# A change to a kernel

A Trainium2 kernel in Tile. Each change is traced through the code before it is run; then its result is given, and at the end why.

## The inputs

From the reference program:

~~~python
kernel_name = 'mk_recurrent_d1_jaxref_r4_6749d9'
~~~

The reference program's inputs, by name, type and shape:

~~~text
L0_attn_x: float32 [8, 512, 512]
L0_attn_Wq: float32 [512, 512]
L0_attn_bq: float32 [512]
L0_attn_Wk: float32 [512, 512]
L0_attn_bk: float32 [512]
L0_attn_Wv: float32 [512, 512]
L0_attn_bv: float32 [512]
L0_attn_Wo: float32 [512, 512]
L0_attn_bo: float32 [512]
L0_ffn_SU_ug: float32 [512]
L0_ffn_SU_dp: float32 [2048]
L0_ffn_Wscale_ug: float32 [4096]
L0_ffn_Wscale_dp: float32 [512]
L0_ffn_W_up: float32 [2048, 512]
L0_ffn_W_gate: float32 [2048, 512]
L0_ffn_W_down: float32 [512, 2048]
~~~

## The kernel

This version passes the check below.

~~~python
from contextlib import ExitStack, contextmanager
import concourse.bass as bass
import concourse.tile as tile
from concourse import mybir
from concourse.masks import make_identity
from concourse._compat import with_exitstack
F32 = mybir.dt.float32
AF = mybir.ActivationFunctionType
ALU = mybir.AluOpType
PSUM = bass.MemoryType.PSUM
DRAM = bass.MemoryType.DRAM
P1, P2, P7, P3, P4, P5, P6 = range(7)
@with_exitstack
def kernel_body(
    ctx: ExitStack,
    tc: tile.TileContext,
    x: bass.AP,
    wq_t: bass.AP,
    wk_t: bass.AP,
    wv_t: bass.AP,
    wo_t: bass.AP,
    wup_t: bass.AP,
    wgate_t: bass.AP,
    wdown_t: bass.AP,
    cols: bass.AP,
    bo: bass.AP,
    wscale_dp: bass.AP,
    out: bass.AP,
):
    nc = tc.nc
    P = 128
    B, L, D = x.shape
    FF = wup_t.shape[1]
    KD = D // P
    NT = L // P
    NF = FF // P
    NG = NF // 2
    NU = NG // 2
    H = L // 2
    EPS = 1e-5
    QSCALE = 32 ** -0.5
    const = ctx.enter_context(tc.tile_pool(name="const", bufs=1))
    xop = ctx.enter_context(tc.tile_pool(name="xop", bufs=1))
    hop = ctx.enter_context(tc.tile_pool(name="hop", bufs=2))
    wpool = ctx.enter_context(tc.tile_pool(name="wpool", bufs=4))
    xin = ctx.enter_context(tc.tile_pool(name="xin", bufs=1))
    t8 = ctx.enter_context(tc.tile_pool(name="t8", bufs=6))
    snap = ctx.enter_context(tc.tile_pool(name="snap", bufs=6))
    small = ctx.enter_context(tc.tile_pool(name="small", bufs=2))
    ps = ctx.enter_context(tc.tile_pool(name="ps", bufs=2, space=PSUM))
    dram = ctx.enter_context(tc.tile_pool(name="dram", bufs=1, space=DRAM))
    @contextmanager
    def background(behind=150):
        at = tc.cur_priority
        tc.cur_priority = at + behind
        yield
        tc.cur_priority = at
    urgent, idle = [], []
    def later(us, fn, *args, soon=False):
        (urgent if soon else idle).append((us, fn, args))
    def pace(ins, us):
        while us > 0 and (urgent or idle):
            t, fn, args = (urgent or idle).pop(0)
            with tc.issue_after(ins.ins):
                fn(*args)
            us -= t
    def catch_up():
        while urgent or idle:
            _, fn, args = (urgent or idle).pop(0)
            fn(*args)
    cols_sb = const.tile([P, cols.shape[1]], F32, tag="cols", name="cols_sb")
    offs = {}
    at = 0
    for name, n in (
        ("bq", KD), ("bk", KD), ("bv", KD), ("su_ug", KD),
        ("su_dp", NF), ("w_up", NF), ("w_gate", NF),
    ):
        offs[name] = at
        at += n
    def col(name, i, n=1):
        return cols_sb[:, offs[name] + i : offs[name] + i + n]
    bo_r = const.tile([P, D], F32, tag="bo_r", name="bo_r")
    ident = const.tile([P, P], F32, tag="ident", name="ident")
    had = const.tile([P, P], F32, tag="had", name="had")
    ones = const.tile([P, 1], F32, tag="ones", name="ones")
    su_ug = const.tile([P, KD], F32, tag="su_ug", name="su_ug")
    su_dp = const.tile([P, NF], F32, tag="su_dp", name="su_dp")
    def load_x(b, t=None, parts=1):
        if t is None:
            t = xin.tile([P, 3, 7, P], F32, tag="x", name=f"x_{b}")
            t = t.rearrange("p c s e -> p (c s e)")[:, : NT * D].rearrange("p (n d) -> p n d", n=NT)
        n = NT // parts
        for i in range(0, NT, n):
            nc.sync.dma_start(
                t[:, i : i + n], x[b, i * P : (i + n) * P, :].rearrange("(n p) d -> p n d", p=P)
            )
        return t
    def layernorm(b, xt, parts=1):
        n = NT // parts
        for i in range(0, NT, n):
            mv = small.tile([P, n, 2], F32, tag="mv", name=f"mv_{b}_{i}")
            for t in range(n):
                st = small.tile([P, 6], F32, tag="st", name=f"st_{b}_{i}_{t}")
                nc.vector.bn_stats(st, xt[:, i + t, :])
                nc.vector.bn_aggr(mv[:, t, :], st)
            rstd = small.tile([P, n], F32, tag="rstd", name=f"rstd_{b}_{i}")
            nc.vector.tensor_scalar(rstd, mv[:, :, 1], EPS, None, ALU.add)
            nc.scalar.activation(rstd, rstd, AF.Sqrt)
            nc.vector.reciprocal(rstd, rstd)
            for t in range(n):
                nc.vector.tensor_scalar(
                    xt[:, i + t, :], xt[:, i + t, :], mv[:, t, 0:1], rstd[:, t : t + 1],
                    ALU.subtract, ALU.mult,
                )
    def first_layernorms(xs):
        mv, rs = (
            snap.tile([P, L], F32, tag="s", name=n)[:, : 4 * NT].rearrange("p (t i) -> p t i", i=2)
            for n in ("mv_first", "rs_first")
        )
        then = []
        def pinned(ins):
            tc.keep_in_program_order(ins)
        for i in range(2 * NT + 1):
            if i < 2 * NT:
                x, r = xs[i // NT][:, i % NT, :], rs[:, i, 0:1]
                st = small.tile([P, 6], F32, tag="st", name=f"st_first_{i}")
                pinned(nc.vector.bn_stats(st, x))
                pinned(nc.vector.bn_aggr(mv[:, i, :], st))
                pinned(nc.vector.tensor_scalar(r, mv[:, i, 1:2], EPS, None, ALU.add))
                nc.scalar.activation(r, r, AF.Sqrt)
            if i:
                x, m, r = xs[(i - 1) // NT][:, (i - 1) % NT, :], mv[:, i - 1, 0:1], rs[:, i - 1, 0:1]
                n = rs[:, i - 1, 1:2]
                pinned(nc.vector.reciprocal(r, r))
                if i <= NT:
                    pinned(nc.vector.scalar_tensor_tensor(n, m, -1.0, r, ALU.mult, ALU.mult))
                    nc.scalar.activation(x, x, AF.Identity, bias=n, scale=r)
                else:
                    pinned(nc.vector.tensor_scalar(x, x, m, r, ALU.subtract, ALU.mult))
    def normalized(b):
        xt = load_x(b)
        d = dram.tile([L, D], F32, tag=f"d_x_{b}", name=f"d_x_{b}")
        kept[f"x_{b}"] = d
        def store():
            nc.sync.dma_start(d.rearrange("(n p) d -> p n d", p=P), xt)
        if b > 3:
            layernorm(b, xt)
            store()
            return
        mv = small.tile([P, NT, 2], F32, tag="mv", name=f"mv_{b}")
        rstd = small.tile([P, NT], F32, tag="rstd", name=f"rstd_{b}")
        def stats(t):
            st = small.tile([P, 6], F32, tag="st", name=f"st_{b}_{t}")
            nc.vector.bn_stats(st, xt[:, t, :])
            nc.vector.bn_aggr(mv[:, t, :], st)
        def root():
            nc.vector.tensor_scalar(rstd, mv[:, :, 1], EPS, None, ALU.add)
            nc.scalar.activation(rstd, rstd, AF.Sqrt)
        def scaled(t):
            if t == 0:
                nc.vector.reciprocal(rstd, rstd)
            nc.vector.tensor_scalar(
                xt[:, t, :], xt[:, t, :], mv[:, t, 0:1], rstd[:, t : t + 1], ALU.subtract, ALU.mult
            )
        def start():
            for t in range(NT):
                later(0.8, stats, t)
            later(0.3, root)
            for t in range(NT):
                later(0.6, scaled, t)
            later(0.0, store)
        at(12, start)
    def squares(b):
        if b % 2:
            z = t8.tile([P, KD, L], F32, tag="t", name=f"z_{b}")
        else:
            z = xin.tile([P, 3, 7, P], F32, tag="x", name=f"z_{b}")
            z = z.rearrange("p c s e -> p (c s e)")[:, : KD * L].rearrange("p (c t) -> p c t", c=KD)
        d = kept[f"x_{b}"].rearrange("(i t) (c j f) -> j t c i f", t=32, j=4, f=32)
        for j in range(4):
            nc.sync.dma_start(z[32 * j : 32 * j + 32].rearrange("p c (i f) -> p c i f", f=32), d[j])
        return z
    def next_tokens(b, xo):
        za, z = squares(b), squares(b + 1)
        def turned(place, z, h):
            for j in range(2):
                later(0.7, nc.vector.transpose, xo[:, place, j : j + 3 : 2, :], z[:, 2 * h + j])
        def less(o, a, b):
            later(1.2, nc.vector.tensor_tensor, xo[:, o, 0:4], xo[:, a, 0:4], xo[:, b, 0:4], ALU.subtract)
        turned(P1, za, 0)
        turned(P2, za, 1)
        def rest():
            turned(P7, z, 0)
            turned(P3, z, 1)
            less(P5, P7, P1)
            less(P6, P3, P5)
            less(P7, P3, P7)
            less(P4, P2, P6)
        at(10, rest)
    def transposed(b, xt, xo):
        s = b % 2
        for t in range(NT):
            pt = ps.tile([P, KD, P], F32, tag="t", name=f"pt_{b}_{t}")
            for c in range(KD):
                nc.tensor.transpose(pt[:, c, :], xt[:, t, c * P : (c + 1) * P], ident)
            q = 2 * (t // 2)
            o = xo[:, :, q : q + 2, t % 2 * P : t % 2 * P + P]
            if s == 0:
                nc.scalar.copy(o[:, P1 : P2 + 1], pt.rearrange("p (h j) t -> p h j t", h=2))
            else:
                b12, b22 = pt[:, 0:2], pt[:, 2:4]
                nc.scalar.copy(o[:, P3], b22)
                nc.vector.tensor_tensor(o[:, P5], b12, o[:, P1], ALU.subtract)
                nc.vector.tensor_tensor(o[:, P6], b22, o[:, P5], ALU.subtract)
                nc.vector.tensor_tensor(o[:, P7], o[:, P3], b12, ALU.subtract)
        if s == 1:
            o = xo[:, :, 0:4]
            nc.vector.tensor_tensor(o[:, P4], o[:, P2], o[:, P6], ALU.subtract)
    def inner_tokens(xo):
        for o, a, b in ((P5, P7, P1), (P6, P3, P5), (P4, P2, P6)):
            later(2.0, nc.vector.tensor_tensor, xo[:, :, o], xo[:, :, a], xo[:, :, b], ALU.subtract)
    def inner_t3(xo, factors):
        for i in factors:
            nc.vector.tensor_tensor(xo[:, i, P7], xo[:, i, P3], xo[:, i, P7], ALU.subtract)
    def encode_tokens(eng, o):
        eng.tensor_tensor(o[..., P5, :], o[..., P7, :], o[..., P1, :], ALU.subtract)
        eng.tensor_tensor(o[..., P6, :], o[..., P3, :], o[..., P5, :], ALU.subtract)
        eng.tensor_tensor(o[..., P4, :], o[..., P2, :], o[..., P6, :], ALU.subtract)
        eng.tensor_tensor(o[..., P7, :], o[..., P3, :], o[..., P7, :], ALU.subtract)
    def encode_weights(eng, w):
        w = w.rearrange("p j s e -> p s j e") if len(w.shape) == 4 else w
        eng.tensor_tensor(w[:, P5], w[:, P7], w[:, P4], ALU.add)
        eng.tensor_tensor(w[:, P6], w[:, P5], w[:, P1], ALU.subtract)
        eng.tensor_tensor(w[:, P3], w[:, P2], w[:, P6], ALU.subtract)
        eng.tensor_tensor(w[:, P7], w[:, P1], w[:, P7], ALU.subtract)
    kept = {}
    inner = {}
    def new_w(name):
        return wpool.tile([P, 2, 7, P], F32, tag="w", name=f"w_{name}")
    def keep_w(name, w):
        d = dram.tile([P, 2 * 7 * P], F32, tag=f"d_{name}", name=f"d_{name}")
        nc.sync.dma_start(d, w.rearrange("p j s e -> p (j s e)"))
        kept[name] = d
        return w
    def stream_w(name):
        w = new_w("%s_%s" % (name[0], name[1] if type(name[1]) is int else "%d_%d" % name[1]))
        if name[0] == "gu":
            u, i = name[1]
            nc.sync.dma_start(w, inner[u][:, i])
        elif name[0] == "down":
            h, i = name[1]
            while wd_made[h] < 4:
                assert urgent or idle
                _, fn, args = (urgent or idle).pop(0)
                fn(*args)
            w = by_factor(w, 4)
            nc.sync.dma_start(w, wd[h][:, i])
        else:
            nc.sync.dma_start(flat(w), kept["%s_%d" % name])
            if name[0] == "o":
                w = by_factor(w)
        return w
    def raw_w(name, src, n0, dn, step, c0, dc):
        w = new_w(name)
        for a in range(2):
            tiles = src[:, c0 + a * dc : c0 + a * dc + P].rearrange("(n p) e -> p n e", p=P)
            for b in range(2):
                n = n0 + b * dn
                place = (P1, P2, P7, P4)[2 * a + b]
                nc.sync.dma_start(w[:, :, place, :], tiles[:, n : n + step + 1 : step])
        return w
    def flat(w):
        return w.rearrange("p j s e -> p (j s e)")
    def by_factor(w, n=1):
        w = flat(w) if len(w.shape) == 4 else w
        w = w[:, : 7 * n * 2 * P] if n == 1 else w[:, : n * 2 * P]
        return w.rearrange("p (s e) -> p s e", e=2 * P)
    def rows_w(w, src, n0, dn):
        for a in range(2):
            for b in range(2):
                n = n0 + b * dn
                nc.sync.dma_start(
                    w[:, (P1, P2, P7, P4)[2 * a + b]], src[n * P : (n + 1) * P, a * 2 * P : (a + 1) * 2 * P]
                )
    wd_made = [0, 0]
    wd = [dram.tile([P, 7, 4, 2 * P], F32, tag=f"d_down_{h}", name=f"d_down_{h}") for h in range(2)]
    def down_w(u, j):
        t = t8.tile([P, 2, 7, P], F32, tag="t", name=f"wd_{u}_{j}")
        w = by_factor(t)
        rows_w(w, wd_f, u + NU * j, NG)
        def encode():
            for o, a, b, op in (
                (P5, P7, P4, ALU.add), (P6, P5, P1, ALU.subtract), (P3, P2, P6, ALU.subtract), (P7, P1, P7, ALU.subtract)
            ):
                later(0.5, nc.vector.tensor_tensor, w[:, o], w[:, a], w[:, b], op)
            later(0.0, store)
        def store():
            nc.sync.dma_start(wd[u // 2][:, :, 2 * (u % 2) + j], w)
            wd_made[u // 2] += 1
        at(8, encode)
    def inner_w(m, u, w0, w1):
        if u not in inner:
            inner[u] = dram.tile([P, 7, 2, 7, P], F32, tag=f"d_gu_{u}", name=f"d_gu_{u}")
        d = inner[u][:, :, ("gate", "up").index(m)]
        def store(c, t):
            nc.sync.dma_start(d[:, :, c, :], t)
        store(P1, w0[:, 0])
        store(P2, w0[:, 1])
        store(P4, w1[:, 1])
        t = xin.tile([P, 3, 7, P], F32, tag="x", name=f"s_{m}_{u}")
        def made(c, i, a, b, op):
            nc.vector.tensor_tensor(t[:, i], a, b, op)
            store(c, t[:, i])
        later(1.0, made, P5, 0, w1[:, 0], w1[:, 1], ALU.add, soon=True)
        later(1.0, made, P6, 1, t[:, 0], w0[:, 0], ALU.subtract, soon=True)
        later(1.0, made, P3, 2, w0[:, 1], t[:, 1], ALU.subtract, soon=True)
        later(1.0, made, P7, 0, w0[:, 0], w1[:, 0], ALU.subtract, soon=True)
    agenda = []
    now = [0, 0]
    def at(place, fn):
        agenda.append((now[0] + place, now[1], fn))
        now[1] += 1
    def advance(n):
        end = now[0] + n
        while agenda and min(agenda)[0] < end:
            step = min(agenda, key=lambda e: e[:2])
            agenda.remove(step)
            now[0] = max(now[0], step[0])
            step[2]()
        now[0] = end
    def drain():
        advance(max([0] + [e[0] + 1 - now[0] for e in agenda]))
    def bank(tag, name, n):
        return ps.tile([P, n, L // n], F32, tag=tag, bufs={"px": 3, "py": 1, "pz": 2, "t": 2}[tag], name=f"{tag}_{name}")
    def group(name, ws, rhs, dst, then, bias=(None, None)):
        n = len(ws)
        u = n
        def product(p, i, first):
            for k in range(n):
                r = rhs(k, i)
                nc.tensor.matmul(
                    p.rearrange("p a t -> p (a t)") if len(r.shape) == 2 else p, ws[k][:, i, :], r,
                    start=(first and k == 0), stop=(k == n - 1), skip_group_check=True,
                )
        def snapshot(what, i):
            s = snap.tile([P, L], F32, tag="s", name=f"{what}_{name}")
            b = bias[min(i, 1)]
            p = px.rearrange("p a t -> p (a t)")
            if b is None:
                nc.scalar.copy(s, p)
            else:
                nc.scalar.activation(s, p, AF.Identity, bias=b)
            return s
        def output(i, s, p):
            pace(nc.vector.tensor_tensor(dst[i], s, p.rearrange("p a t -> p (a t)"), ALU.add), 1.7)
        px, py, pz = (bank(t, name, 2) for t in ("px", "py", "pz"))
        sums = {}
        def p1():
            product(px, P1, True)
            sums["a"] = snapshot("sa", 0)
        def p2():
            product(py, P2, True)
            output(0, sums["a"], py)
        def p6():
            product(px, P6, False)
            sums["b"] = snapshot("sb", 1)
        def p7():
            product(pz, P7, True)
        def p5():
            product(px, P5, False)
            sums["c"] = snapshot("sc", 2)
            output(2, sums["c"], pz)
        def p3():
            product(px, P3, False)
        def p4():
            product(pz, P4, False)
            output(1, sums["b"], pz)
            then(px.rearrange("p a t -> p (a t)"))
        at(0, p1)
        at(u, p2)
        at(3 * u, p6)
        at(5 * u, p7)
        at(6 * u, p5)
        at(9 * u, p3)
        at(11 * u, p4)
        advance(7 * u)
        between()
    def token_groups(name, n, tok, wts, dst, add=None, early=None, done=None, last=None):
        px, py, pz = {}, {}, {}
        sums, ws = {}, {}
        def product(p, i, g, first, ks=None, cs=range(2)):
            if i not in ws:
                ws[i] = wts(i)
            for k in ks or range(n):
                t = tok(k, i)
                for c in cs:
                    nc.tensor.matmul(
                        p[:, c], t[:, (2 * g + c) * P : (2 * g + c + 1) * P], ws[i](k),
                        start=(first and k == 0 and c == cs[0]), stop=(k == n - 1), skip_group_check=True,
                    )
        def read(what, o, a, s, g):
            if o is None:
                o = snap.tile([P, 2, 2 * P], F32, tag="s", name=f"{what}_{name}_{g}")
            if add is None:
                nc.scalar.copy(o, px[g])
            else:
                pace(nc.vector.tensor_tensor(o, px[g], add(a, s, g), ALU.add), 1.3)
            return o
        def output(o, p, a, s, g):
            pace(nc.vector.tensor_tensor(dst(a, s, g), o, p, ALU.add), 1.0)
            if done:
                done(a, s, g)
        def p1(g, ks=None):
            if g not in px:
                px[g] = bank("px", f"{name}_{g}", 2)
            product(px[g], P1, g, True, ks)
            if ks is None or n - 1 in ks:
                sums["a", g] = read("sa", None, 0, 0, g)
        def p7(g, ks=None):
            if g not in pz:
                pz[g] = bank("pz", f"{name}_{g}", 2)
            if g == 1 and last:
                if "t" not in pz:
                    pz["t"] = bank("t", name, 2)
                product(pz[g], P7, g, True, ks, cs=(0,))
                product(pz["t"], P7, g, True, ks, cs=(1,))
            else:
                product(pz[g], P7, g, True, ks)
        def p2(g):
            py[g] = bank("py", f"{name}_{g}", 2)
            product(py[g], P2, g, True)
            output(sums["a", g], py[g], 0, 0, g)
        def p6(g):
            product(px[g], P6, g, False)
            sums["b", g] = read("sb", None, 1, 0, g)
        def p5(g):
            product(px[g], P5, g, False)
            s = read("sc", None, 1, 1, g)
            if g == 0 or not last:
                output(s, pz[g], 1, 1, g)
                return
            for c in range(2):
                nc.vector.tensor_tensor(dst(1, 1, g)[:, c], s[:, c], pz[g if c == 0 else "t"][:, c], ALU.add)
            done(1, 1, g)
        def p3(g):
            product(px[g], P3, g, False)
            read("", dst(0, 1, g), 0, 1, g)
            if done:
                done(0, 1, g)
        def p4(g):
            if g == 0 or not last:
                product(pz[g], P4, g, False)
                output(sums["b", g], pz[g], 1, 0, g)
                return
            for c in range(2):
                p = pz[g if c == 0 else "t"]
                product(p, P4, g, False, cs=(c,))
                nc.vector.tensor_tensor(dst(1, 0, g)[:, c], sums["b", g][:, c], p[:, c], ALU.add)
                last(c)
        steps = [(p, g) for p in (p1, p7) for g in range(2)]
        place = 0
        if early:
            a, b = range(early), range(early, n)
            for p, g in steps:
                at(place, lambda p=p, g=g: p(g, a))
                place += early
            place = max([place] + [e[0] - now[0] for e in agenda])
            for p, g in steps:
                at(place, lambda p=p, g=g: p(g, b))
                place += n - early
            steps = []
        steps += [(p2, 0), (p6, 0), (p2, 1), (p6, 1)]
        steps += [(p, g) for p in (p5, p3, p4) for g in range(2)]
        for p, g in steps:
            at(place, lambda p=p, g=g: p(g))
            place += n
        advance(place)
        between()
    def block_product(name, w, x, out, add, done):
        px, py, pz = (bank(t, name, 2) for t in ("px", "py", "pz"))
        sums = {}
        def product(p, i, first):
            for lane in range(2):
                nc.tensor.matmul(
                    p[:, lane], w[:, lane, i, :], x[:, i, :],
                    start=(first and lane == 0), stop=True, skip_group_check=True,
                )
        def read(what, m, q):
            s = snap.tile([P, 2, H], F32, tag="s", name=f"{what}_{name}")
            if add is None:
                nc.scalar.copy(s, px)
            else:
                nc.vector.tensor_tensor(s, px, add[:, m, :, q], ALU.add)
            return s
        def p1():
            product(px, P1, True)
            sums["a"] = read("sa", 0, 0)
        def p2():
            product(py, P2, True)
            nc.vector.tensor_tensor(out[:, 0, :, 0], sums["a"], py, ALU.add)
        def p7():
            product(pz, P7, True)
        def p6():
            product(px, P6, False)
            sums["b"] = read("sb", 1, 0)
        def p5():
            product(px, P5, False)
            sums["c"] = read("sc", 1, 1)
            nc.vector.tensor_tensor(out[:, 1, :, 1], sums["c"], pz, ALU.add)
        def p3():
            product(px, P3, False)
            if add is None:
                nc.scalar.copy(out[:, 0, :, 1], px)
            else:
                nc.vector.tensor_tensor(out[:, 0, :, 1], px, add[:, 0, :, 1], ALU.add)
        def p4():
            product(pz, P4, False)
            nc.vector.tensor_tensor(out[:, 1, :, 0], sums["b"], pz, ALU.add)
            if done:
                done()
        for place, fn in ((0, p1), (2, p2), (3, p7), (4, p6), (8, p5), (12, p3), (13, p4)):
            at(place, fn)
        advance(7)
    def x_rhs(xo):
        return lambda k, i: xo[:, i, k : k + 3 : 2, :]
    def attention(p, xo, co, get_w):
        def project(m, g, then):
            w = get_w(m, g)
            r = t8.tile([P, 2, 2, L], F32, tag="t", name=f"{m}_{p}_{g}")
            b = (col("b" + m, g), col("b" + m, g + 2))
            def whole(px):
                nc.scalar.activation(r[:, 0, 1], px, AF.Identity, bias=b[0])
                then(r)
            group(
                f"{m}_{p}_{g}", [w[:, 0], w[:, 1]], x_rhs(xo),
                (r[:, 0, 0], r[:, 1, 0], r[:, 1, 1]), whole, b,
            )
        def elu_plus_one(r, name):
            neg = t8.tile([P, 2, 2, L], F32, tag="t", name=f"neg_{name}")
            for h in range(2):
                nc.scalar.activation(neg[:, h], r[:, h], AF.Relu, scale=-1.0)
                nc.scalar.activation(neg[:, h], neg[:, h], AF.Exp, scale=-1.0)
                nc.vector.scalar_tensor_tensor(r[:, h], r[:, h], 1.0, neg[:, h], ALU.add, ALU.max)
        def heads(g):
            phi = {}
            def with_k(k):
                phi["k"] = k
                elu_plus_one(k, f"k_{p}_{g}")
            def with_v(v):
                k = phi["k"]
                for h in range(2):
                    nc.gpsimd.tensor_tensor(v[:, h], v[:, h], k[:, h], ALU.mult)
                at(4, lambda: sums(k, v))
            def sums(k, v):
                for h in range(2):
                    for s in range(2):
                        nc.vector.tensor_tensor_scan(
                            k[:, h, s], ones.to_broadcast([P, L]), v[:, h, s], 0.0, ALU.mult, ALU.add
                        )
            def with_q(q):
                k = phi["k"]
                elu_plus_one(q, f"q_{p}_{g}")
                for h in range(2):
                    nc.vector.scalar_tensor_tensor(
                        co[:, g, h : h + 3 : 2, :], k[:, h], QSCALE, q[:, h], ALU.mult, ALU.mult
                    )
                encode_tokens(nc.gpsimd, co[:, g])
            project("k", g, with_k)
            project("v", g, with_v)
            project("q", g, with_q)
        for g in range(2):
            heads(g)
    def put_by(name, t):
        d = dram.tile([P, NT * D], F32, tag=f"d_{name}", name=f"d_{name}")
        nc.sync.dma_start(d, t.rearrange("p n d -> p (n d)"))
        kept[name] = d
    def fetch(name):
        t = t8.tile([P, NT, D], F32, tag="t", name=name)
        nc.sync.dma_start(t.rearrange("p n d -> p (n d)"), kept[name])
        return t
    def block(t, a, g):
        return t[:, 2 * g : 2 * g + 2, a * 2 * P : (a + 1) * 2 * P]
    def project_out(p, co, get_w):
        ws = [get_w("o", k) for k in range(2)]
        r = [t8.tile([P, NT, D], F32, tag="t", name=f"o_{p}_{s}") for s in range(2)]
        def bias(a, s, g):
            return bo_r[:, a * 2 * P : (a + 1) * 2 * P].unsqueeze(1).to_broadcast([P, 2, 2 * P])
        token_groups(
            f"o_{p}", 2, lambda k, i: co[:, k, i, :], lambda i: lambda k: ws[k][:, i],
            lambda a, s, g: block(r[s], a, g), bias,
        )
        for s in range(2):
            put_by(f"s_{p}_{s}", r[s])
    def gate(p, f, xo, get_w):
        w = get_w("gate", f)
        g = t8.tile([P, 2, 2, L], F32, tag="t", name=f"g_{p}_{f}")
        def with_gate(px):
            nc.scalar.activation(g[:, 0, 0], g[:, 0, 0], AF.Silu, scale=col("w_gate", f))
            nc.scalar.activation(g[:, 0, 1], px, AF.Silu, scale=col("w_gate", f))
            nc.scalar.activation(g[:, 1], g[:, 1], AF.Silu, scale=col("w_gate", f + NG))
        group(
            f"gate_{p}_{f}", [w[:, 0], w[:, 1]], x_rhs(xo),
            (g[:, 0, 0], g[:, 1, 0], g[:, 1, 1]), with_gate,
        )
        return g
    def up(p, f, g, xo, ho, get_w):
        w = get_w("up", f)
        r = t8.tile([P, 2, 2, L], F32, tag="t", name=f"u_{p}_{f}")
        def with_up(px):
            nc.gpsimd.tensor_tensor(ho[:, P1], g[:, 0, 0], r[:, 0, 0], ALU.mult)
            nc.vector.tensor_tensor(ho[:, P7], g[:, 0, 1], px, ALU.mult)
            nc.gpsimd.tensor_tensor(ho[:, P2 : P3 + 1 : 2], g[:, 1], r[:, 1], ALU.mult)
            encode_tokens(nc.gpsimd, ho)
        group(
            f"up_{p}_{f}", [w[:, 0], w[:, 1]], x_rhs(xo),
            (r[:, 0, 0], r[:, 1, 0], r[:, 1, 1]), with_up,
        )
    def hidden_unit(p, u, xo, ho, get_w, last):
        def new(name):
            return t8.tile([P, 2, 2, 2, H], F32, tag="t", name=f"{name}_{p}_{u}")
        def outer(i, out, add=None, done=None):
            w = get_w("gu", (u, i))
            block_product(f"gu_{p}_{u}_{i}", w, xo[:, i], out, add, done)
        def whole(t, lane):
            return t[:, :, lane].rearrange("p m q t -> p m (q t)")
        def sub(eng, c, a, b):
            eng.tensor_tensor(ho[:, :, c], ho[:, :, a], ho[:, :, b], ALU.subtract)
        def gated(t, a, s, eng):
            g = whole(t, 0)
            for m in range(2):
                nc.scalar.activation(g[:, m], g[:, m], AF.Silu, scale=col("w_gate", u + m * NU + a * NG))
            eng.tensor_tensor(ho[:, :, (P1, P7, P2, P3)[2 * a + s]], g, whole(t, 1), ALU.mult)
        eng = nc.vector if last else nc.gpsimd
        ra, rv, ru1 = new("a"), new("v"), new("u1")
        rest = {}
        def with_u1():
            rest["u3"] = r = new("u3")
            for m in range(2):
                nc.gpsimd.tensor_tensor(r[:, m], ru1[:, m], rv[:, m], ALU.add)
        def with_r():
            for m in range(2):
                nc.gpsimd.tensor_tensor(rv[:, m], rv[:, m], rr[:, m], ALU.add)
            gated(rv, 1, 1, nc.gpsimd)
        def with_c12():
            gated(rest["u3"], 0, 1, eng)
            sub(eng, P5, P7, P1)
            sub(eng, P6, P3, P5)
            sub(eng, P7, P3, P7)
        def with_c21():
            gated(ru1, 1, 0, eng)
            sub(eng, P4, P2, P6)
        outer(P1, ra)
        outer(P5, rv)
        outer(P6, ru1, ra, with_u1)
        outer(P2, ra, ra, lambda: gated(ra, 0, 0, nc.gpsimd))
        rr = new("r")
        outer(P7, rr, ru1, with_r)
        while "u3" not in rest:
            advance(1)
        outer(P3, rest["u3"], rest["u3"], with_c12)
        outer(P4, ru1, rr, with_c21)
    def down(p, half, hos, get_w, ds=None, ss=None, ys=None):
        if half == 0:
            ds = [t8.tile([P, NT, D], F32, tag="t", name=f"dn_{p}_{s}") for s in range(2)]
        parts = {}
        final = half == 1 and p == B // 2 - 1
        def rows(s, g, c=None, a=None):
            n = slice(2 * g, 2 * g + 2) if c is None else slice(2 * g + c, 2 * g + c + 1)
            cs = slice(0, D) if a is None else slice(a * 2 * P, (a + 1) * 2 * P)
            nc.sync.dma_start(
                out[2 * p + s, n.start * P : n.stop * P, cs].rearrange("(n p) d -> p n d", p=P),
                ys[s][:, n, cs],
            )
        def gated(a, s, g):
            d, r, y = (block(t[s], a, g) for t in (ds, ss, ys))
            nc.scalar.activation(d, d, AF.Silu)
            (nc.vector if final and (a, s) == (1, 0) else nc.gpsimd).tensor_tensor(r, r, d, ALU.mult)
            nc.vector.tensor_tensor(y, y, r, ALU.add)
            parts[s, g] = parts.get((s, g), 0) + 1
            if final and (a, s, g) == (0, 0, 1):
                rows(s, g, None, a)
            elif parts[s, g] == 2:
                rows(s, g)
        def gated_last(c):
            d, r, y = (block(t[0], 1, 1)[:, c : c + 1] for t in (ds, ss, ys))
            nc.scalar.activation(d, d, AF.Silu)
            nc.vector.tensor_tensor(r, r, d, ALU.mult)
            nc.vector.tensor_tensor(y, y, r, ALU.add)
            rows(0, 1, c, 1)
        def wts(i):
            w = get_w("down", (half, i))
            return lambda k: w[:, k]
        def at_ds(a, s, g):
            return block(ds[s], a, g)
        token_groups(
            f"dn_{p}_{half}", 4, lambda k, i: hos[k // 2][:, k % 2, i, :], wts, at_ds,
            at_ds if half else None, 3 if p == 0 else 2, gated if half else None,
            gated_last if final else None,
        )
        if half == 0:
            for s in range(2):
                put_by(f"d_{p}_{s}", ds[s])
    def load_y(p, s):
        y = t8.tile([P, NT, D], F32, tag="t", name=f"y_{p}_{s}")
        nc.sync.dma_start(y, x[2 * p + s].rearrange("(n p) d -> p n d", p=P))
        return y
    def butterfly(eng, dst, src, h):
        s = src.rearrange("p (a t h) e -> p a t (h e)", t=2, h=h)
        d = dst.rearrange("p (a t h) e -> p a t (h e)", t=2, h=h)
        eng.tensor_tensor(d[:, :, 0], s[:, :, 0], s[:, :, 1], ALU.add)
        eng.tensor_tensor(d[:, :, 1], s[:, :, 0], s[:, :, 1], ALU.subtract)
    def folded_w(name, src, f):
        w = raw_w(f"{name}_{f}", src, 0, 2, 1, f * P, NG * P)
        places = (slice(P1, P7 + 1, 2), slice(P2, P4 + 1, 3))
        rs = []
        def butterflies():
            t = t8.tile([P, 2, 2, 2, 2, P], F32, tag="t", name=f"r_{name}_{f}")
            r2, r = t[:, 0], t[:, 1]
            rs.append(r)
            a, b = (w[:, :, place, :] for place in places)
            nc.vector.tensor_tensor(r2[:, 0], a, b, ALU.add)
            nc.vector.tensor_tensor(r2[:, 1], a, b, ALU.subtract)
            nc.vector.tensor_tensor(r[:, :, 0], r2[:, :, 0], r2[:, :, 1], ALU.add)
            nc.vector.tensor_tensor(r[:, :, 1], r2[:, :, 0], r2[:, :, 1], ALU.subtract)
        def fold():
            for b in range(2):
                p = ps.tile([P, 2, 2, P], F32, tag="t", name=f"pw_{name}_{f}_{b}")
                tc.keep_in_program_order(
                    nc.tensor.matmul(
                        p.rearrange("p j a e -> p (j a e)"), had,
                        rs[0][:, b].rearrange("p j a e -> p (j a e)"), start=True, stop=True,
                    )
                )
                for j in range(2):
                    nc.scalar.activation(
                        w[:, j, places[b], :], p[:, j], AF.Copy, scale=su_ug[:, 2 * b + j : 2 * b + j + 1]
                    )
        def encode():
            encode_weights(nc.vector, w)
            folded[name, f] = w
            if f >= NU:
                with background():
                    inner_w(name, f - NU, folded[name, f - NU], w)
        return w, [(6, butterflies), (5, fold), (9, encode)]
    folded = {}
    wd_f = dram.tile([FF, D], F32, tag="wd_f", name="wd_f")
    def load_down(o):
        nc.sync.dma_start(rs[:, o % 2], wdown_t[:, o * P : (o + 1) * P].rearrange("(c p) e -> p c e", p=P))
    def butterflies_down(o, then):
        r, r2 = rs[:, o % 2], rs[:, 2]
        def half(i, dst, src, h):
            s = src.rearrange("p (a t h) e -> p a t (h e)", t=2, h=h)
            d = dst.rearrange("p (a t h) e -> p a t (h e)", t=2, h=h)
            nc.vector.tensor_tensor(d[:, :, i], s[:, :, 0], s[:, :, 1], (ALU.add, ALU.subtract)[i])
        def scale(i):
            n = r[:, NF // 2 * i : NF // 2 * (i + 1)]
            w = wsc_r[:, o * P : (o + 1) * P].unsqueeze(1).to_broadcast([P, NF // 2, P])
            nc.vector.tensor_tensor(n, n, w, ALU.mult)
        for i in range(2):
            later(1.2, scale, i)
        for h, dst, src in ((8, r2, r), (4, r, r2), (2, r2, r), (1, r, r2)):
            for i in range(2):
                later(1.2, half, i, dst, src, h)
        later(0.0, then)
    def fold_down(o):
        r = rs[:, o % 2]
        for a in range(NF // 4):
            p = ps.tile([P, 4, P], F32, tag="t", name=f"pwd_{o}_{a}")
            tc.keep_in_program_order(
                nc.tensor.matmul(
                    p.rearrange("p c e -> p (c e)"), had,
                    r[:, 4 * a : 4 * a + 4].rearrange("p c e -> p (c e)"), start=True, stop=True,
                )
            )
            for c in range(4):
                nc.scalar.activation(
                    r[:, 4 * a + c], p[:, c], AF.Copy, scale=su_dp[:, 4 * a + c : 4 * a + c + 1]
                )
        nc.sync.dma_start(wd_f[:, o * P : (o + 1) * P].rearrange("(c p) e -> p c e", p=P), r)
    def first_half_down():
        n = 4 * 2 * P
        w = [rd[:, i * n : (i + 1) * n] for i in range(7)]
        for a in range(2):
            for b in range(2):
                t = w[(P1, P2, P7, P4)[2 * a + b]].rearrange("p (u j e) -> u p j e", u=2, j=2)
                d = wd_f[:, a * 2 * P : (a + 1) * 2 * P].rearrange("(b j u p) e -> b u p j e", b=2, j=2, p=P)
                for u in range(2):
                    nc.sync.dma_start(t[u], d[b, u])
        def factors():
            for i, x, y, op in (
                (P5, P7, P4, ALU.add), (P6, P5, P1, ALU.subtract), (P3, P2, P6, ALU.subtract), (P7, P1, P7, ALU.subtract)
            ):
                later(1.2, nc.vector.tensor_tensor, w[i], w[x], w[y], op, soon=True)
            later(0.0, at, 4, store, soon=True)
        def store():
            nc.sync.dma_start(wd[0].rearrange("p i k e -> p (i k e)"), rd)
            wd_made[0] = 4
        at(8, factors)
    sources = {"q": wq_t, "k": wk_t, "v": wv_t}
    def first_w(m, g):
        if m == "gate":
            return folded_w(m, wgate_t, g)
        if m == "up":
            return folded_w(m, wup_t, g)
        name, eng = f"{m}_{g}", nc.gpsimd
        if m == "o":
            t = new_w(name)
            w = by_factor(t)
            rows_w(w, wo_t, g, 2)
        else:
            t = w = raw_w(name, sources[m], 0, 2, 1, g * P, 2 * P)
        def encode():
            encode_weights(eng, w)
            keep_w(name, t)
        return w, [(5, encode)]
    def later_w(m, g):
        return stream_w((m, g)), []
    queue = []
    for p in range(B // 2):
        queue += [(p, m, g) for g in range(2) for m in ("k", "v", "q")]
        for u in range(NU):
            if p == 0:
                queue += [(p, m, f) for m in ("gate", "up") for f in (u, u + NU)]
            else:
                queue += [(p, "gu", (u, i)) for i in (P1, P5, P6, P2, P7, P3, P4)]
            if u == 0:
                at_o = len(queue) - (2 if p == 0 else 0)
                queue[at_o:at_o] = [(p, "o", 0), (p, "o", 1)]
            if u % 2:
                queue += [(p, "down", (u // 2, i)) for i in (P1, P7, P2, P6, P5, P3, P4)]
    ahead = []
    def ask(n):
        while queue and len(ahead) < n:
            p, m, g = queue.pop(0)
            w, steps = (first_w if p == 0 and m != "down" else later_w)(m, g)
            ahead.append({"key": (m, g), "w": w, "steps": steps, "traced": 0, "asked": 0, "place": 0})
    def step_of(e):
        def step():
            if e["traced"] < len(e["steps"]):
                e["traced"] += 1
                e["steps"][e["traced"] - 1][1]()
        return step
    def get_w(m, g):
        ask(3)
        e = ahead.pop(0)
        w = e["w"]
        assert e["key"] == (m, g), (e["key"], m, g)
        for _ in e["steps"]:
            step_of(e)()
        for i, e in enumerate(ahead):
            left = (len(e["steps"]) + 1) // 2 if i > 0 and e["key"][0] != "o" else 0
            while e["asked"] < len(e["steps"]) - left:
                e["place"] = max(now[0] + e["steps"][e["asked"]][0], e["place"] + 4)
                at(e["place"] - now[0], step_of(e))
                e["asked"] += 1
        return w
    xs = [
        load_x(b, hop.tile([P, 2, 7, D], F32, tag="h", name=f"x_{b}")[:, 0, :NT], parts=4 - 2 * b)
        for b in range(2)
    ]
    nc.scalar.dma_start(cols_sb, cols)
    make_identity(nc, ident)
    had2 = t8.tile([P, P], F32, tag="t", name="had2")
    src = ident
    for i in range(7):
        dst = had if i % 2 == 0 else had2
        s = src.rearrange("p (a t h) -> p a t h", t=2, h=1 << i)
        d = dst.rearrange("p (a t h) -> p a t h", t=2, h=1 << i)
        nc.gpsimd.tensor_tensor(d[:, :, 0, :], s[:, :, 0, :], s[:, :, 1, :], ALU.add)
        nc.gpsimd.tensor_tensor(d[:, :, 1, :], s[:, :, 0, :], s[:, :, 1, :], ALU.subtract)
        src = dst
    xo = xop.tile([P, 7, 7, H], F32, tag="xo", name="xo_0")
    first_layernorms(xs)
    for b in range(2):
        transposed(b, xs[b], xo)
    nc.vector.memset(ones, 1.0)
    nc.vector.tensor_scalar(su_ug, col("su_ug", 0, KD), D ** -0.5, None, ALU.mult)
    nc.vector.scalar_tensor_tensor(
        su_dp, col("su_dp", 0, NF), FF ** -0.5, col("w_up", 0, NF), ALU.mult, ALU.mult
    )
    co = hop.tile([P, 2, 7, L], F32, tag="h", name="co_0")
    rd = hop.tile([P, 2, 7, L], F32, tag="h", name="rd").rearrange("p m s t -> p (m s t)")
    rs = rd[:, : 3 * NF * P].rearrange("p (i c e) -> p i c e", i=3, e=P)
    wsc_r = rd[:, 3 * NF * P : 3 * NF * P + D]
    groups = [0]
    def begin_down():
        nc.sync.dma_start(wsc_r, wscale_dp.partition_broadcast(P))
        load_down(0)
        at(12, lambda: chain_down(0))
    def chain_down(o):
        def folded_block():
            fold_down(o)
            if o + 2 < KD:
                at(8, lambda: load_down(o + 2))
            if o + 1 == KD:
                at(8, first_half_down)
        def then():
            at(10, folded_block)
            if o + 1 < KD:
                at(4, lambda: chain_down(o + 1))
        butterflies_down(o, then)
    plan = {
        0: [begin_down], 1: [lambda: load_down(1)],
        2: [lambda: nc.sync.dma_start(bo_r, bo.partition_broadcast(P))],
    }
    for n, u, j in ((16, 2, 0), (17, 2, 1), (18, 3, 0), (19, 3, 1)):
        plan.setdefault(n, []).append(lambda u=u, j=j: down_w(u, j))
    def between():
        for step in plan.pop(groups[0], []):
            with background():
                step()
        groups[0] += 1
    for p in range(B // 2):
        if p:
            catch_up()
            inner_tokens(xo)
            co = hop.tile([P, 2, 7, L], F32, tag="h", name=f"co_{p}")
        attention(p, xo, co, get_w)
        if p:
            catch_up()
            inner_t3(xo, (P1, P5, P6, P2, P7))
            at(9, lambda: inner_t3(xo, (P3, P4)))
        more = p + 1 < B // 2
        hos = []
        for u in range(NU):
            if p == 0:
                gs = [gate(p, u, xo, get_w)]
                gs.append(gate(p, u + NU, xo, get_w))
                if u == 0:
                    project_out(p, co, get_w)
                ho = hop.tile([P, 2, 7, L], F32, tag="h", name=f"ho_{p}_{u}")
                for m in range(2):
                    up(p, u + m * NU, gs[m], xo, ho[:, m], get_w)
            else:
                ho = hop.tile([P, 2, 7, L], F32, tag="h", name=f"ho_{p}_{u}")
                hidden_unit(p, u, xo, ho, get_w, u % 2 == 1)
                if u == 0:
                    project_out(p, co, get_w)
            hos.append(ho)
            if more and u < 2:
                with background():
                    normalized(2 * p + 2 + u)
            if u == 1:
                down(p, 0, hos, get_w)
                hos = []
        if more:
            catch_up()
            next_tokens(2 * p + 2, xo)
        ds = [fetch(f"d_{p}_{s}") for s in range(2)]
        ss, ys = [], []
        at(7, lambda: ss.extend([fetch(f"s_{p}_{s}") for s in range(2)]))
        at(15, lambda: ys.extend([load_y(p, s) for s in range(2)]))
        down(p, 1, hos, get_w, ds, ss, ys)
        drain()
_OUT = (8, 512, 512)
def kernel(**inputs):
    import numpy as np
    import concourse.bacc as bacc
    from concourse.bass_utils import run_bass_kernel_spmd
    a = {k[3:]: np.asarray(v) for k, v in inputs.items()}
    def columns(v):
        return v.reshape(-1, 128).T
    laid = {
        "x": a["attn_x"],
        "wq_t": a["attn_Wq"].T,
        "wk_t": a["attn_Wk"].T,
        "wv_t": a["attn_Wv"].T,
        "wo_t": a["attn_Wo"].T,
        "wup_t": a["ffn_W_up"].T,
        "wgate_t": a["ffn_W_gate"].T,
        "wdown_t": a["ffn_W_down"].T,
        "cols": np.concatenate(
            [
                columns(a[n])
                for n in (
                    "attn_bq", "attn_bk", "attn_bv", "ffn_SU_ug", "ffn_SU_dp", "ffn_Wscale_ug",
                )
            ],
            axis=1,
        ),
        "bo": a["attn_bo"],
        "wscale_dp": a["ffn_Wscale_dp"],
    }
    nc = bacc.Bacc("TRN2", target_bir_lowering=False, num_devices=1)
    arrays, args = {}, []
    for name, v in laid.items():
        v = np.ascontiguousarray(v)
        arrays[f"in_{name}_dram"] = v
        args.append(
            nc.dram_tensor(f"in_{name}_dram", v.shape, mybir.dt.from_np(v.dtype), kind="ExternalInput").ap()
        )
    args.append(nc.dram_tensor("out_0_dram", _OUT, F32, kind="ExternalOutput").ap())
    with tile.TileContext(nc) as tc:
        kernel_body(tc, *args)
    r = run_bass_kernel_spmd(nc, [arrays], core_ids=[0])
    return r.results[0]["out_0_dram"]
~~~

## The check

Each version is built for the chip and then run in the instruction-level simulator with its race detector on. The run must end, and the outputs must be finite and agree with the reference within bounds. A version can fail by a data race, a semaphore race, a deadlock, NaN or inf, wrong values, a read of memory that it has not written, or a refusal by the build. The simulator fills memory that was never written with NaN and refuses most reads of bytes that still belong to an earlier tile. Tile gives a tile its slot at its first write; tiles of one tag take their slots in the order in which the code first writes them, while other ready work may be reordered; a deadlock over slots is found when the kernel is built.

## Change 1, to the kernel above

~~~diff
--- before.py
+++ after.py
@@ -143,7 +143,7 @@
         kept[f"x_{b}"] = d
         def store():
             nc.sync.dma_start(d.rearrange("(n p) d -> p n d", p=P), xt)
-        if b > 3:
+        if b > 2:
             layernorm(b, xt)
             store()
             return
@@ -260,8 +260,8 @@
             if name[0] == "o":
                 w = by_factor(w)
         return w
-    def raw_w(name, src, n0, dn, step, c0, dc):
-        w = new_w(name)
+    def raw_w(name, src, n0, dn, step, c0, dc, w=None):
+        w = new_w(name) if w is None else w
         for a in range(2):
             tiles = src[:, c0 + a * dc : c0 + a * dc + P].rearrange("(n p) e -> p n e", p=P)
             for b in range(2):
@@ -709,8 +709,8 @@
         d = dst.rearrange("p (a t h) e -> p a t (h e)", t=2, h=h)
         eng.tensor_tensor(d[:, :, 0], s[:, :, 0], s[:, :, 1], ALU.add)
         eng.tensor_tensor(d[:, :, 1], s[:, :, 0], s[:, :, 1], ALU.subtract)
-    def folded_w(name, src, f):
-        w = raw_w(f"{name}_{f}", src, 0, 2, 1, f * P, NG * P)
+    def folded_w(name, src, f, room=None):
+        w = raw_w(f"{name}_{f}", src, 0, 2, 1, f * P, NG * P, room)
         places = (slice(P1, P7 + 1, 2), slice(P2, P4 + 1, 3))
         rs = []
         def butterflies():
@@ -813,13 +813,26 @@
             encode_weights(eng, w)
             keep_w(name, t)
         return w, [(5, encode)]
+    def weights_ahead(u):
+        def begin(m, src, f):
+            t = t8.tile([P, 2, 7, P], F32, tag="t", name=f"w_{m}_{f}")
+            _, steps = folded_w(m, src, f, t)
+            place = 10
+            for _, step in steps:
+                at(place, step)
+                place += 7
+        at_ = 2
+        for m, src in (("gate", wgate_t), ("up", wup_t)):
+            for f in (u, u + NU):
+                at(at_, lambda m=m, src=src, f=f: begin(m, src, f))
+                at_ += 12
     def later_w(m, g):
         return stream_w((m, g)), []
     queue = []
     for p in range(B // 2):
         queue += [(p, m, g) for g in range(2) for m in ("k", "v", "q")]
         for u in range(NU):
-            if p == 0:
+            if p == 0 and u < NU - 1:
                 queue += [(p, m, f) for m in ("gate", "up") for f in (u, u + NU)]
             else:
                 queue += [(p, "gu", (u, i)) for i in (P1, P5, P6, P2, P7, P3, P4)]
@@ -832,7 +845,7 @@
     def ask(n):
         while queue and len(ahead) < n:
             p, m, g = queue.pop(0)
-            w, steps = (first_w if p == 0 and m != "down" else later_w)(m, g)
+            w, steps = (first_w if p == 0 and m not in ("down", "gu") else later_w)(m, g)
             ahead.append({"key": (m, g), "w": w, "steps": steps, "traced": 0, "asked": 0, "place": 0})
     def step_of(e):
         def step():
@@ -923,7 +936,7 @@
         more = p + 1 < B // 2
         hos = []
         for u in range(NU):
-            if p == 0:
+            if p == 0 and u < NU - 1:
                 gs = [gate(p, u, xo, get_w)]
                 gs.append(gate(p, u + NU, xo, get_w))
                 if u == 0:
@@ -932,16 +945,26 @@
                 for m in range(2):
                     up(p, u + m * NU, gs[m], xo, ho[:, m], get_w)
             else:
+                if p == 0:
+                    catch_up()
+                    inner_t3(xo, (P1, P5, P6, P2, P7))
+                    at(9, lambda: inner_t3(xo, (P3, P4)))
+                    with background():
+                        normalized(3)
                 ho = hop.tile([P, 2, 7, L], F32, tag="h", name=f"ho_{p}_{u}")
                 hidden_unit(p, u, xo, ho, get_w, u % 2 == 1)
                 if u == 0:
                     project_out(p, co, get_w)
             hos.append(ho)
-            if more and u < 2:
+            if more and u < 2 and (p, u) != (0, 1):
                 with background():
                     normalized(2 * p + 2 + u)
             if u == 1:
+                if p == 0:
+                    weights_ahead(NU - 1)
                 down(p, 0, hos, get_w)
+                if p == 0:
+                    inner_tokens(xo)
                 hos = []
         if more:
             catch_up()
~~~

### Trace

1. The diff in order, with B=8, L=D=512, and FF=2048 assumed (NF=16, NG=8, NU=4):
- `normalized`: `b > 2`, so b=3 takes the direct `layernorm` path (xin, `d_x_3`).
- `raw_w` and `folded_w`: the weight tile may be supplied.
- `weights_ahead(u)`: four folds in tag `t` of `t8` (6 slots) plus PSUM tag `t`.
- `queue`, `ask`: at p=0, u=3 requests `gu` tiles instead of gate/up.
- Main loop: p=0, u=3 runs `catch_up`, `inner_t3`, `normalized(3)`, `hidden_unit`. `normalized(3)` leaves u=1. `weights_ahead(3)` precedes `down(0,0)` and `inner_tokens(xo)` follows it.

2. Is `inner[3]` written before it is streamed? Let T=0 be the start of `down(0,0)`. Begins run at 2, 14, 26, 38 (gate 3, gate 7, up 3, up 7); butterflies, fold and encode come 10, 17, 24 later. In `token_groups`, `place = max([place] + ...)` becomes 38, from the last begin, so the late parts of p1/p7 run at 38 to 41, p2 at 42 and 50, p5 at 58 and 62, p4 at 74 and 78, and the end is 82. Gate 7 encodes at 38 and up 7 at 62, both inside this window.

3. `inner_w` stores P1, P2 and P4 at encode; P5, P6, P3, P7 are urgent items at 1.0 each. `output` paces 1.0, so 42, 50, 58, 62 take the four gate items and 74, 78 take two up items. The first output of group gate 2 paces 1.7 and takes the last two. `get_w("up", 2)` is the first to look ahead to `("gu",(3,P1))`, two groups later. Every slot of both halves is traced as written before any `nc.sync.dma_start(w, inner[u][:, i])`. No KeyError and no unwritten read.

4. Do the supplied tiles exhaust `t8`? First writes in order: w_gate_3 (2), r_gate_3 (12), w_gate_7 (14), r_gate_7 (24), w_up_3 (26), r_up_3 (36), w_up_7 (38), ds0 (42), r_up_7 (48), ds1 (58). r tiles are freed by their folds at 19, 31, 43, 55. At 42 the live tiles are w_gate_3, w_gate_7, w_up_3, r_up_3, w_up_7, ds0: six. r_up_7 takes the slot of r_up_3, whose fold needs neither; ds1 takes that of r_up_7. The gate weights go after the item at 62, which is issued after an output into ds1, and ds1 already has a slot. r_gate_2 at about 72 and r_gate_6 at 80 use those two slots.

5. Remaining up items are tied after the first output into g_0_2. That tile needs a slot while w_up_3 and w_up_7 are held; ds0 and ds1 leave by `put_by`, so one is available without those items. No cycle. Unit 1's u_0_5 and g_0_5 finish at T=8 and depend on none of the new tiles.

6. xin has one slot: x_2, then the s tiles, then x_3, then z_2. x_2's idle pieces start 12 after unit 0 and unit 1's outputs have room for their roughly 6 units. `catch_up` at u=3 traces every remaining s item before `load_x(3)`. `layernorm(3)` and its store are traced at once, and `squares(3)` comes later, so `kept["x_3"]` exists.

7. Is `xo` in the right form? Inner places 0 to 3 are P1, P2, P7, P3 raw, which `x_rhs` reads as k and k+2. `inner_tokens` writes only P5, P6, P4 (places 5, 6, 4), so unit 2's gate/up reads are unaffected. It needs raw P7, and `catch_up` at u=3 traces it before `inner_t3` changes P7.

8. Does `inner_t3` overtake unit 2? The last group, up 6, has p5 at 12, p3 at 18, p4 at 22, and advances 14. Thus only outer P3 and P4 remain, at +4 and +8. The diff changes P1, P5, P6, P2, P7 at once and `at(9, ...)` changes P3 and P4. Those are first used by the sixth and seventh `outer`, at 35 or later. It closes.

9. `hidden_unit` has no `pace`; can `wd` items starve? `down_w(3,1)` comes after group 19, its encode at +8, after `catch_up`. `stream_w` for down (1,P1) is asked at the sixth `outer` (now 35), and its loop pops idle until `wd_made[1]` is 4; the items are there, so the assert holds. Until then wd_3_1 is live with a, v, u1, u3, r: six tiles, exactly the slots. u_0_6 and g_0_6 leave through up 6's p4 at +8.

10. Unit 2 with wd tiles: u_0_6 is first written before up 2's p4 is traced, and seven tiles may want slots. That p4 and its `with_up` release g_0_2 and u_0_2 without needing u_0_6, so the write only delays.

11. `down(0,1)` uses early=3, so k=2 reads `hos[1][:, 0]` at P1 and P7 early. Place P1 is written in the done of outer P2. Place P7 gets its last write in `with_c12`, at 13 after outer P3 starts, that is 6 into outer P4's window of 7. Both are traced before `down`. P2 and P4, from `with_c21` at +6, are read after the agenda maximum of at least 15.

12. PSUM: fold tiles use tag `t`, which the p=0 down does not use. px and pz are held longer in `down(0,0)`, yet the folds do not need them. The Trainium skill says a matmul with `first_mm` clears its whole bank on the quadrants written; each fold tile is its own bank, so no open group is cleared. Operands are the same fp32 forms as in the earlier folds.

13. Arithmetic: the queue holds `gu` in the order P1, P5, P6, P2, P7, P3, P4, matching the `outer` calls. Gate scales index `u + m*NU + a*NG`, and the up scale sits in `su_dp`, so p=0 gives the same product. `next_tokens` afterwards rewrites places 0 to 3, and p=1 redoes `inner_tokens`.

14. No fault was found. The riskiest access is the streamed read of `inner[3]`, closed by the urgent items finishing in group gate 2, ahead of `get_w("up", 2)`. The residual risk is a `t8` slot cycle at exactly six live tiles. The forecast is a pass.

Verdict before the run: it passes the check (chance of passing: 80 in 100).

### Result

The version passed the check. It also gave the right result on a Trainium2 chip.

## Why change 1 passed

A near version deadlocked:

~~~text
DeadlockException: Deadlock detected!
Tile s_gate_3_1425 (needed by I-1446, InstTensorTensor from kernel.py::312) is waiting for a slot of tag 'x' of pool 'xin' (bufs=1); all of that tag's slots are held by x_3_1307.
Tile r_up_6_1711 (needed by I-1712, InstTensorTensor from kernel.py::721) is waiting for a slot of tag 't' of pool 't8' (bufs=6); all of that tag's slots are held by g_0_2_1624, g_0_6_1686, w_gate_3_1323, w_gate_7_1368, w_up_3_1386, w_up_7_1408.
If the tiles on a line above must be live at the same time, raise bufs= for their tag or give some of them another tag.
  line 1014, in kernel: with tile.TileContext(nc) as tc:
~~~

From that version to this one:

~~~diff
--- before.py
+++ after.py
@@ -144,5 +144,5 @@
         def store():
             nc.sync.dma_start(d.rearrange("(n p) d -> p n d", p=P), xt)
-        if b > 3:
+        if b > 2:
             layernorm(b, xt)
             store()
@@ -950,4 +950,6 @@
                     inner_t3(xo, (P1, P5, P6, P2, P7))
                     at(9, lambda: inner_t3(xo, (P3, P4)))
+                    with background():
+                        normalized(3)
                 ho = hop.tile([P, 2, 7, L], F32, tag="h", name=f"ho_{p}_{u}")
                 hidden_unit(p, u, xo, ho, get_w, u % 2 == 1)
@@ -955,5 +957,5 @@
                     project_out(p, co, get_w)
             hos.append(ho)
-            if more and u < 2:
+            if more and u < 2 and (p, u) != (0, 1):
                 with background():
                     normalized(2 * p + 2 + u)
~~~

The riskiest place is the single slot of `xin`, shared by x_3 and the `s` tiles of `inner_w`. `normalized(3)` now follows `catch_up()` in unit 3 of p=0, which traces every pending `made` item first. With `if b > 2:` x_3 runs `layernorm` and `store()` at once, so its release waits on no paced item.

The near version loaded x_3 after unit 1, before `weights_ahead`. Its pieces went to `idle` through `at(12, start)`. By recount, `down(0,0)` has no paced output between 12 and 42, because the last one of unit 1 falls at 8. The encode of gate 7 at 38 puts four `soon=True` items in `urgent`, and `(urgent or idle)` takes those first. So s_gate_3 is wanted while x_3 holds the slot, as the message says. w_gate_3, w_gate_7, w_up_3 and w_up_7 cannot leave `t8`. With g_0_2 and g_0_6 they fill its six slots, and r_up_6 waits. Likely the x_3 pieces were then tied behind outputs needing a `t8` slot after r_up_6; the message does not print that link.

The rule comes from code and message: work that frees a one-slot tile is at risk when it queues behind work that needs that slot. Queueing so is not enough: by recount x_2 queues so behind s_gate_1 in unit 1, and that passes; it deadlocks if the outputs that carry the freeing work wait for slots which the blocked work holds. The chip result was right; the near version gave no program.

The trace in hindsight. The forecast was right. Step 6 decided it: `catch_up` traces all remaining `s` items before `load_x(3)`. It did not say what a paced x_3 ahead of those items risks, namely that `urgent` items overtake `idle` ones. One statement in step 6 is false: "x_2, then the s tiles". The `s` tiles of unit 0 (s_gate_0, s_up_0) precede x_2, which is loaded only after unit 0. The step counts for `down(0,0)` (38, 42, 62, 82), the six tiles at 42 and the group numbers in step 9 recount correctly. Step 14's doubt about a `t8` cycle is settled for this build. Step 1 assumed FF=2048, which the printed shape of `L0_ffn_W_up`, [2048, 512], gives.

To carry over. When work is moved between paced queues in this kernel, check for each one-slot tag whether the items that release its present tile can be overtaken by priority items that need the slot.
